# A change to a kernel

A Trainium2 kernel in raw Bass. Each change is traced through the code before it is run; then its result is given, and at the end why.

## The inputs

From the reference program:

~~~python
kernel_name = 'mk_gnn_ffn_d4_gnn_r16_9f5d5f'
~~~

The reference program's inputs, by name, type and shape:

~~~text
x: float32 [625, 768]
src: int32 [10000]
dst: int32 [10000]
edge_type_3: int32 [10000]
node_type_3: int32 [625]
L0_gnn_t: float32 []
L0_gnn_W1: float32 [768, 1536]
L0_gnn_b1: float32 [1536]
L0_gnn_bn_gamma: float32 [1536]
L0_gnn_bn_beta: float32 [1536]
L0_gnn_bn_mean: float32 [1536]
L0_gnn_bn_var: float32 [1536]
L0_gnn_W2: float32 [1536, 768]
L0_gnn_b2: float32 [768]
L0_ffn_gate_w: float32 [8, 768]
L0_ffn_w1: float32 [8, 768, 192]
L0_ffn_b1: float32 [8, 192]
L0_ffn_w2: float32 [8, 192, 768]
L0_ffn_b2: float32 [8, 768]
L1_gnn_W1: float32 [768, 768]
L1_gnn_b1: float32 [768]
L1_gnn_W2: float32 [768, 768]
L1_gnn_b2: float32 [768]
L1_ffn_router_w: float32 [8, 768]
L1_ffn_w1: float32 [8, 128, 768]
L1_ffn_w2: float32 [8, 768, 128]
L2_gnn_W1: float32 [1024, 768]
L2_gnn_att_src1: float32 [8, 128]
L2_gnn_att_dst1: float32 [8, 128]
L2_gnn_b1: float32 [1024]
L2_gnn_W2: float32 [768, 1024]
L2_gnn_att_src2: float32 [1, 768]
L2_gnn_att_dst2: float32 [1, 768]
L2_gnn_b2: float32 [768]
L2_ffn_slot_params: float32 [768, 8, 4]
L2_ffn_scale: float32 []
L2_ffn_W_down: float32 [8, 768, 96]
L2_ffn_b_down: float32 [8, 96]
L2_ffn_W_up: float32 [8, 96, 768]
L2_ffn_b_up: float32 [8, 768]
L3_gnn_node_emb: float32 [3, 128]
L3_gnn_w_rel1: float32 [3, 896, 896]
L3_gnn_w_root1: float32 [896, 896]
L3_gnn_b1: float32 [896]
L3_gnn_w_rel2: float32 [3, 896, 768]
L3_gnn_w_root2: float32 [896, 768]
L3_gnn_b2: float32 [768]
L3_gnn_w_rel3: float32 [3, 768, 768]
L3_gnn_w_root3: float32 [768, 768]
L3_gnn_b3: float32 [768]
L3_ffn_gate_w: float32 [8, 768]
L3_ffn_w1: float32 [8, 768, 192]
L3_ffn_b1: float32 [8, 192]
L3_ffn_w2: float32 [8, 192, 768]
L3_ffn_b2: float32 [8, 768]
~~~

## The kernel

This version passes the check below. Parts that the changes do not touch are left out, as marked.

~~~python
import numpy as np
import concourse.bass as bass
import concourse.mybir as mybir
from concourse.alu_op_type import AluOpType as ALU
from contextlib import ExitStack
f32, f32r = mybir.dt.float32, mybir.dt.float32r
bf16, i16, i32, u32 = mybir.dt.bfloat16, mybir.dt.int16, mybir.dt.int32, mybir.dt.uint32
ACT = mybir.ActivationFunctionType
AX = mybir.AxisListType
P = 128
NODES, D = 625, 768
NT, TN = 5, 125
NP = NODES + 1
CH = [(0, 314), (314, 312)]
KD = D // P
# ... lines 16 to 46 left out
HEADS, HEAD_DIM = 8, 128
# ... lines 48 to 50 left out
RING = 3
TURN_LAG = 2
LOW_LAG = 3
# ... lines 54 to 62 stand in the diff
CONSTS = 25
UP_UNITS = dict(g0=12, f0=12, f1=8, f3=12)
DOWN = {
    "g0d": (12, 384, 2, 2), "f0d": (12, 384, 2, 2), "g1a": (6, 384, 2, 2), "g1b": (6, 384, 2, 2),
    "f1d": (8, 384, 2, 2), "g2a": (6, 256, 4, 3), "g2b": (8, 384, 2, 2),
# ... lines 68 to 70 left out
def down_units(key):
    k, _, chunks, per = DOWN[key]
# ... lines 73 to 79 left out
FIRST_UNIT, at = {}, 0
for kind, key in SEQ_A + SEQ_B + SEQ_C:
    FIRST_UNIT[kind, key] = at
# ... lines 83 to 86 left out
COLS, at = {}, 0
# ... lines 88 to 91 left out
    at += n
NCOLS = at
def job_of(s, j):
# ... lines 95 to 107 stand in the diff
        user[b] = sem, value
        groups.append((label, idx))
        closing.append((label, idx))
    def give_back(label, n):
        spare.extend(where[label, i][0] for i in n)
    def turned_behind(label, sem, following, first=0, between=None):
        several(label, NT, sem, first)
# ... lines 115 to 117 left out
        for n in range(NT):
            add(label, NT + n, sem, first + NT + n + 1)
# ... lines 120 to 127 left out
    def several(label, n, sem, first=0, per=1):
        for i in range(n):
            add(label, i, sem, first + (i + 1) * per)
    def several_from(label, first, n, sem):
        for i in range(first, first + n):
            add(label, i, sem, i + 1)
    def sweep(label, before_last=()):
# ... lines 135 to 139 left out
    def ffn(f, tiles):
# ... lines 141 to 152 left out
                add(f + "_cB", j - lag, f + "_weighted", j - lag + 1)
        if f == "f1":
# ... lines 155 to 160 stand in the diff
    sweep("A", (("g0_maxT", 0, "g0_max_read", 1), ("g0_maxB", 0, "g0_maxB_read", 1)))
    for j in range(2 * KD):
# ... lines 163 to 172 left out
    several("g2_foldT", 1, "g2_fold_read")
    several("g1a", 2 * NT, "g1a_read")
# ... lines 175 to 192 stand in the diff
        if h < HEADS:
            several_from("g2p_agg", 2 * h, 2, "g2p_mean")
        if h == 0:
            pairs("g2p_uvT", 2)
        if h:
            several_from("g2p_outT", 2 * (h - 1), 2, "g2p_relu")
# ... lines 199 to 211 stand in the diff
            pairs("g2q_uvB", 0, 4)
        closing.extend(ends)
        give_back("g2b", range(c * NT, (c + 1) * NT))
# ... lines 215 to 242 left out
def families():
# ... lines 244 to 246 left out
        for layer, total in totals:
# ... lines 248 to 254 left out
    for kind in ("aggregated", "centre"):
        family(kind, each("f0 g1 f1 g2 f3", NT))
    for half in ("high", "low"):
        family("T_" + half, each("f0_x f1_x g2_x f2_x g3a_h g3b_h g3c_h f3_x", 2 * NT))
        for layer in "f0_x f1_x g2_x f2_x g3a_h g3b_h g3c_h f3_x".split():
# ... lines 260 to 264 left out
    for layer in "g0_x f0_x f1_x g2_x f2_x g3a_h g3b_h g3c_h f3_x".split():
# ... lines 266 to 269 left out
    for kind, n in (("routed", 1), ("routerT_read", 2), ("shifted", 1), ("exp", 1), ("probs", 1), ("combine", 4),
                    ("cT_pad", 1), ("combineT", NT), ("cpad_clear", 1)):
# ... lines 272 to 287 left out
    family("acc", each("g3a g3b g3c", 2 * NT * FEEDS))
    for kind, a, r in (("hot", 2 * ET, 2 * ET), ("hot_used", ET - SPANS, ET - SPANS), ("rounded", SPANS * NT, R_DRAINS),
# ... lines 290 to 296 stand in the diff
    for kind, n in (("rows_high", 2), ("rows_low", 2), ("colT_read", 2), ("fifth", 1)):
        family(kind, each("g2p g2q", n))
    return table
FAMILY = families()
def network(nc, x_in, edges_in, wa, wb, wc, cols_in, bias_in, rows_in, att_in, scalars_in, w_down_in,
            w_up_in, emb_in, types_in, w1_in, w2_in, heads_in, out):
    ctx = ExitStack()
    with ctx:
        sems = {}
        def S(event):
            name = FAMILY.get(event, (event, 0))[0]
            if name not in sems:
                sems[name] = ctx.enter_context(nc.semaphore(name))
            return sems[name]
        def E(event, count):
            return S(event), count + FAMILY.get(event, (event, 0))[1]
# ... lines 313 to 316 left out
        def up32(n):
            return -(-n // 32) * 32
# ... lines 319 to 324 left out
        def at_(name, shape, dt, off):
            return nc.alloc_sbuf_tensor_at(name, shape, dt, offset=off)
# ... lines 327 to 329 left out
        XT = region(2 * up32(K1 * NP * 4) + 64)
        HT = region(2 * 12 * NP * 4)
        NM = region(2 * NT * D1 * 4)
        xt_lo_off = XT + up32(K1 * NP * 4)
# ... lines 334 to 350 left out
        src_hot = at_("src_hot", [P, OSLOTS, NODES], bf16, XT)
        dst_hot = at_("dst_hot", [P, OSLOTS, CH[0][1]], bf16, XT + up32(OSLOTS * NODES * 2))
        msg = at_("msg", [TN, NT, D], f32, xt_lo_off)
        xT_full = at_("xT_full", [P, KD, NP], f32, xt_lo_off)
# ... lines 355 to 362 stand in the diff
        prob_early = [at_(f"prob_early{i}", [TN, NT, NP], f32, (ht_lo_off, HT)[i] + 7488) for i in range(2)]
        uB_early = [at_(f"uB_early{i}", [TN, 2, NP], f32, (ht_lo_off, HT)[i]) for i in range(2)]
        def prob_of(layer, h):
            return prob_early[h] if layer == "g2p" and h < 2 else prob[h % 2]
        def uB_of(layer, h):
            return uB_early[h] if layer == "g2p" and h < 2 else uB[h % 2]
# ... lines 369 to 386 left out
        TSLOTS = 6
        tmp_off = region(TSLOTS * CH[0][1] * 4)
# ... lines 389 to 428 left out
        a_cols, a_src5, a_max = sm(NT * 16), sm(NT * 8), sm(NT * 8)
# ... lines 430 to 433 left out
        emb = at_("emb", [RELS, TYPE_DIM], f32, tmp_off + 3200)
        rows_K = at_("rows_K", [P, NP], f32r, gat_small)
        uvT = [at_(f"uvT{i}", [40, NP], f32r, gat_small + (i + 1) * up32(NP * 4)) for i in range(2)]
        assert gat_small + 3 * up32(NP * 4) <= NM + 2 * NT * D1 * 4
        sel = at_("sel", [P, HEADS, P], f32r, ht_lo_off + 8 * NP * 4)
        uv = [at_(f"uv{i}", [TN, NT, 40], f32r, ht_lo_off + 8 * NP * 4 + 4096 + i * 800) for i in range(2)]
# ... lines 440 to 449 stand in the diff
        f2s = [NM]
        def f2_new(name, shape):
            off = f2s[0]
            f2s[0] += up32(int(np.prod(shape[1:])) * 4)
# ... lines 454 to 476 left out
        rounded = at_("rounded", [TN, NT, HALF], f32, tmp_off)
        assert NT * HALF * 4 <= TSLOTS * CH[0][1] * 4
        parts_off = XT + up32(OSLOTS * (NODES + 2 * HALF) * 2) + 704
        fraction_parts = at_("fraction_parts", [TN, NT, HALF], f32, up32(parts_off))
        assert up32(parts_off) + NT * HALF * 4 <= xt_lo_off
        fraction_sums = at_("fraction_sums", [TN, NT, HALF], f32, HT + 52224)
# ... lines 483 to 489 stand in the diff
        def r_view(buffer, d):
            s0, s1, wide = R_BANKS[d % R_RANKS]
# ... lines 492 to 500 left out
        def await_group(engine, label, i):
            engine.wait_ge(*E("group_closed", CLOSED[label, i] + 1))
# ... lines 503 to 517 left out
        def _(sp):
# ... lines 519 to 522 left out
            def load(first, src, width):
                def body(u, q, k):
                    sp.wait_ge(*E("unit_split", u - RING + 1))
# ... lines 526 to 531 left out
            sp.wait_ge(*E("g2_h2", 2 * NT))
# ... lines 533 to 547 left out
        def _(pool):
# ... lines 549 to 561 left out
            made = 5
            for q in range(4):
                rows = slice(32 * q, 32 * q + 4)
                for kind, a, b, first in ((0, 0, P, True), (1, 0, 64, True), (1, 64, P, False), (2, 0, P, False)):
                    pool.wait_ge(*E("consts", made))
# ... lines 567 to 572 left out
                pool.wait_ge(*E("consts", made))
# ... lines 574 to 576 left out
            pool.wait_ge(*E("consts", made))
            def split(width, before=0):
                def body(u, q, k):
                    pool.wait_ge(*E(f"raw_full{k}", 16 * q + 16))
                    if not (isinstance(u, int) and u < RING):
                        pool.wait_ge(*E("unit_used", u - RING + 1))
# ... lines 583 to 585 left out
                    pool.tensor_tensor(w_lo[:, k, 0:width], raw[:, k, 0:width], f(w_hi[:, k, 0:width]),
                                       ALU.subtract).then_inc(S("unit_split"), 1)
# ... lines 588 to 591 left out
            for u in range(RING, 2 * RING):
                split(UNIT)(u, u // RING, u % RING)
            pool.wait_ge(*E("g0_bias_full", 16))
# ... lines 595 to 601 stand in the diff
            for i, u in enumerate(range(shared, after)):
                k = u % RING
                pool.wait_ge(*E(f"raw_full{k}", 16 * (u // RING) + 16))
                pool.wait_ge(*E("unit_used", u - RING + 1))
                pool.wait_ge(*E("unit_rounded", i + 1))
                pool.tensor_tensor(w_lo[:, k, 0:UNIT], raw[:, k, 0:UNIT], f(w_hi[:, k, 0:UNIT]),
                                   ALU.subtract).then_inc(S("unit_split"), 1)
# ... lines 609 to 612 left out
        def _(act):
# ... lines 614 to 623 left out
            def tile_high(label, k, n):
                for i, (a, b) in ((2 * n, (0, 4)), (2 * n + 1, (4, k))):
                    await_group(act, label, i)
                    act.activation(xT_hi[:, a:b, n * TN:(n + 1) * TN],
                                   bank(label, i)[:, 0:(b - a) * TN].rearrange("p (k n) -> p k n", n=TN),
                                   ACT.Copy).then_inc(S(label + "_high"), 1)
# ... lines 630 to 632 left out
            def normal_rows(s):
                for n in range(NT + TURN_LAG):
                    if n < NT:
# ... lines 636 to 641 left out
                        if s == "g1":
                            act.wait_ge(*E("g1_xn", n + 1))
                            act.activation(nm_hi[:, n, 0:D], xn_g1[:, n], ACT.Copy).then_inc(S("g1_nodes_high"), 1)
                    if n >= TURN_LAG and s != "g1":
                        tile_high(s + "_xT", KD, n - TURN_LAG)
            def nodes_high(full, width, src, high, before=0):
                for n in range(NT):
                    act.wait_ge(*E(full, before + n + 1))
                    act.activation(nm_hi[:, n, 0:width], src[:, n, 0:width], ACT.Copy).then_inc(S(high), 1)
# ... lines 651 to 726 left out
            def product_high(n):
                act.wait_ge(*E("g0_num_full", n + 1))
                act.activation(nm_hi[:, n, 0:D], msg[:, n], ACT.Copy).then_inc(S("g0_num_high"), 1)
            for n in range(NT):
# ... lines 731 to 735 left out
                act.activation(e_hi[:, n], e_full[n % 2][:], ACT.Copy).then_inc(S("g0_exp_high"), 1)
# ... lines 737 to 743 left out
            act.activation(gates[:, :, 0], cols[:, COLS["f0_gate"][0]:COLS["f3_gate"][1]].rearrange(
                "p (k e) -> p k e", e=EXPERTS), ACT.Copy).then_inc(S("gates_high"), 1)
            def turned_rows():
                act.wait_ge(*E("g0_num_low", NT))
                for i in range(2 * NT):
                    n, (a, b) = i // 2, ((0, 4), (4, KD))[i % 2]
                    await_group(act, "g0_xT", i)
                    act.activation(xT_full[:, a:b, n * TN:(n + 1) * TN],
                                   bank("g0_xT", i)[:, 0:(b - a) * TN].rearrange("p (k n) -> p k n", n=TN),
                                   ACT.Copy).then_inc(S("g0_xT_copied"), 1)
# ... lines 754 to 796 left out
            act.activation(folded_1[:, :, 0:16], bank("g2_foldT", 0)[:, 0:16 * KD].rearrange("p (k c) -> p k c", c=16),
                           ACT.Copy).then_inc(S("g2_fold_high"), 1)
# ... lines 799 to 807 left out
            def rows_high(layer, c):
                c0, cn = CH[c]
# ... lines 810 to 822 stand in the diff
                    act.activation(uvT[half][:, a * TN:b * TN], bank(layer + "_uvT", i)[0:40, 0:(b - a) * TN], ACT.Copy
                                   ).then_inc(S(layer + "_uvT_read"), 1)
            def shifts(layer, h):
                for i in range(4):
                    c0, cn = CH[i % 2]
                    await_group(act, layer + "_uvB", 4 * h + i)
                    act.activation(uB_of(layer, h)[:, i // 2, c0:c0 + cn], bank(layer + "_uvB", 4 * h + i)[0:TN, 0:cn],
                                   ACT.Copy).then_inc(S(layer + "_uvB_read"), 1)
            def powers(layer, h, s):
                made = NT * h + s
                if s == 0:
                    act.wait_ge(*E(layer + "_uvB_read", 4 * h + 4))
                    act.wait_ge(*E(layer + "_fifth", 1))
                    if h >= 4:
                        await_group(act, "g2p_agg", 2 * (h - 2) + 1)
                if made >= 3:
                    act.wait_ge(*E(layer + "_greater", made - 2))
                act.activation(prob_of(layer, h)[:, s], uB_of(layer, h)[:, 0], ACT.Exp, bias=a_cols[0:TN, 16 * s + h:16 * s + h + 1])
                act.activation(lesser[:, made % 3], uB_of(layer, h)[:, 1], ACT.Exp,
                               bias=a_src5[0:TN, 8 * s + h:8 * s + h + 1]).then_inc(S(layer + "_powers"), 1)
            for i in range(4 * NT):
                n, c = i % NT, i // NT
                await_group(act, "g2a", i)
                act.activation(h1[:, n, 2 * c:2 * c + 2, 0:HEAD_DIM],
                               bank("g2a", i)[0:TN, 0:256].rearrange("p (h d) -> p h d", h=2), ACT.Copy
# ... lines 848 to 861 stand in the diff
                    act.wait_ge(*E("unit_used", u - RING + 1))
                    act.activation(w_hi[:, u % RING, 0:UNIT], raw[:, u % RING, 0:UNIT], ACT.Copy
                                   ).then_inc(S("unit_rounded"), 1)
            def head_out(h):
                for i, (a, b) in enumerate(((0, 4), (4, NT))):
                    await_group(act, "g2p_outT", 2 * h + i)
                    if h:
                        act.wait_ge(*E("g2p_low", h))
                    act.activation(head_T[:, a * TN:b * TN], bank("g2p_outT", 2 * h + i)[:, 0:(b - a) * TN],
# ... lines 871 to 883 stand in the diff
                for n in range(NT):
                    await_group(act, "g2b", c * NT + n)
                    act.activation(h2[:, n, 2 + c * 384:2 + (c + 1) * 384], bank("g2b", c * NT + n)[0:TN, 0:384], ACT.Copy
# ... lines 887 to 893 stand in the diff
            for s in range(NT):
                powers("g2q", 0, s)
# ... lines 896 to 911 left out
            act.dma_start(node_type_i[:], types_in.to_broadcast([RELS, NODES])).then_inc(S("types_loaded"), 16)
# ... lines 913 to 977 left out
        def _(dve):
# ... lines 979 to 983 left out
            TT, TS, STT = dve.tensor_tensor, dve.tensor_scalar, dve.scalar_tensor_tensor
# ... lines 985 to 1043 left out
            def clear_pad(name):
                dve.memset(f(xT_hi[:, :, NODES:NP]), 0.0).then_inc(S(name), 1)
                dve.memset(f(xT_lo[:, :, NODES:NP]), 0.0).then_inc(S(name), 1)
# ... lines 1047 to 1059 left out
            def split_destinations():
                link(TS(dst_adds[:], edge[:, 1], float(HALF), None, ALU.is_ge))
                TS(dst_place[:], dst_adds[:], -float(HALF), None, ALU.mult).then_inc(S("dst_split"), 1)
                dve.wait_ge(*E("dst_split", 1))
                TT(dst_place[:], dst_place[:], edge[:, 1], ALU.add).then_inc(S("dst_split"), 1)
                TS(dst_adds[:], dst_adds[:], FRACTION - 1.0, 1.0, ALU.mult, ALU.add).then_inc(S("dst_split"), 1)
# ... lines 1066 to 1069 left out
            def one_hots(label, source, target, during):
                def hot(label, source, t, k):
                    TS(src_hot[0:TN, k], iota[:, 0:NODES], source[:, t:t + 1], None, ALU.is_equal
                       ).then_inc(S(label + "_hot"), 1)
                    TS(dst_hot[0:TN, k], iota[:, 0:HALF + 1], dst_place[:, t:t + 1], dst_adds[:, t:t + 1],
                       ALU.is_equal, ALU.mult).then_inc(S(label + "_hot"), 1)
# ... lines 1076 to 1097 left out
                for span, (first, tiles) in enumerate(zip(SPAN_FIRST, SPAN_TILES)):
                    for t in range(OSLOTS):
                        if span:
                            if t < OSLOTS - 1:
                                dve.wait_ge(*E(label + "_hot_used", first - span + 1 - OSLOTS + t + 1))
# ... lines 1103 to 1108 left out
                    for q in range(1, tiles // OSLOTS):
                        for k in range(OSLOTS):
                            dve.wait_ge(*E(label + "_hot_used", first - span + (q - 1) * OSLOTS + k + 1))
# ... lines 1112 to 1173 left out
            def route(s):
# ... lines 1175 to 1228 left out
                if s != "f1":
                    dve.wait_ge(*E(s + "_rows_split", 1))
                    TS(bias8_signed[:], f(bias8_parts[:]), sign, None, ALU.mult).then_inc(S(s + "_rows_split"), 1)
# ... lines 1232 to 1234 left out
            def clear_before(s, event, count):
                dve.wait_ge(*E(event, count))
                dve.memset(cpad[:], 0.0).then_inc(S(s + "_cpad_clear"), 1)
                dve.memset(f(cT[:, NODES:NP]), 0.0).then_inc(S(s + "_cT_pad"), 1)
                clear_pad(s + "_xT_pad")
            def attention_begin():
                dve.memset(f(sel[:]), 0.0).then_inc(S("sel"), 1)
                dve.wait_ge(*E("sel", 1))
                for q in range(4):
                    at = slice(32 * q, 32 * q + 8)
                    dve.tensor_copy(sel[at], ident[at, at].unsqueeze(2).to_broadcast([8, HEADS, P])).then_inc(S("sel"), 1)
                for half in range(2):
                    dve.memset(f(uv[half][:, :, 8:32]), 0.0).then_inc(S("uv_pads"), 1)
                    dve.memset(f(uvT[half][:, NODES:NP]), 0.0).then_inc(S("uv_pads"), 1)
                dve.memset(f(folded_2[:]), 0.0).then_inc(S("second_folded"), 1)
                dve.wait_ge(*E("second_folded", 2 * HEADS + 1))
# ... lines 1251 to 1253 left out
                dve.wait_ge(*E("g2_masked", 2 * NT))
                dve.tensor_reduce(no_edge[0:TN], maskT[:], AX.X, ALU.max).then_inc(S("no_edge"), 1)
# ... lines 1256 to 1285 left out
            def messages(span, q):
                if (span, q) == (0, 3):
# ... lines 1288 to 1298 left out
                    TS(bn_s, col("bn_var"), 1e-5, None, ALU.add).then_inc(S("bn_var"), 1)
# ... lines 1300 to 1340 left out
            dve.memset(f(xT_hi[:, :, NODES:NP]), 0.0).then_inc(S("g0_xT_pad"), 1)
            dve.wait_ge(*E("g0_num_low", NT))
            dve.memset(xT_full[:, :, NODES:NP], 0.0).then_inc(S("g0_xT_pad"), 1)
# ... lines 1344 to 1390 left out
            def fold_second(kind):
                dve.wait_ge(*E("w2_loaded", 32))
                for k in range(HEADS):
                    made = kind * HEADS + k
                    if made >= 2:
                        dve.wait_ge(*E("second_folded", made - 1))
# ... lines 1397 to 1418 left out
            messages_low("g1b", "g1b_agg", KD)
            await_group(dve, "g1b_agg", 2 * KD - 1)
# ... lines 1421 to 1448 stand in the diff
                    TT(rows_K[64:P, c0:c0 + cn], bank(layer + "_rows", c)[0:64, 0:cn], f(rows_K[0:64, c0:c0 + cn]),
                       ALU.subtract).then_inc(S(layer + "_rows_low"), 1)
            scores = a_cols[0:TN].rearrange("p (n t e) -> p n t e", t=2, e=8)
            def score_columns(layer):
                for i, (a, b) in enumerate(((0, 4), (4, NT))):
# ... lines 1454 to 1459 left out
                TS(v8(a_src5), scores[:, :, 0], 0.2, None, ALU.mult).then_inc(S(layer + "_fifth"), 1)
            def shift_parts(layer, half, heads):
# ... lines 1462 to 1464 left out
                dve.wait_ge(*E(layer + "_max_done", NT * heads))
                link(TT(most, most, no_edge[0:TN].unsqueeze(2).to_broadcast([TN, NT, 4]), ALU.subtract))
                link(TT(most, most, target, ALU.add))
                link(STT(leaky, most, 0.2, most, ALU.mult, ALU.max))
                TT(both[:, :, 0:4], target, leaky, ALU.subtract)
# ... lines 1470 to 1477 stand in the diff
                        dve.wait_ge(*E(layer + "_powers", made + 1))
                        STT(pr[:, s], pr[:, s], 3.0, lesser[:, made % 3], ALU.min, ALU.max
                            ).then_inc(S(layer + "_greater"), 1)
                    if s:
# ... lines 1482 to 1497 stand in the diff
                total = prob8[0:TN, NT * h:NT * h + NT]
                def sums(i):
# ... lines 1500 to 1502 left out
                for i, (a, b) in enumerate(parts):
                    await_group(dve, "g2p_agg", 2 * h + i)
                    TS(total[:, a:b], sums(i)[:, :, HEAD_DIM], 1e-16, None, ALU.add).then_inc(S("g2p_sum"), 1)
# ... lines 1506 to 1509 left out
                for i, (a, b) in enumerate(parts):
                    TT(mean[:, h % 2, a:b], sums(i)[:, :, 0:HEAD_DIM],
                       total[:, a:b].unsqueeze(2).to_broadcast([TN, b - a, HEAD_DIM]), ALU.mult
                       ).then_inc(S("g2p_mean"), 1)
            def head_low(h):
# ... lines 1515 to 1521 stand in the diff
                if h == 3:
                    for half in (hT_hi, hT_lo):
                        dve.memset(f(half[:, 0:HEADS, NODES:NP]), 0.0).then_inc(S("hT_pads"), 1)
                if h >= 3:
                    head_low(h - 3)
            rows_low("g2q")
# ... lines 1528 to 1533 left out
            await_group(dve, "g2p_agg", 2 * HEADS - 1)
# ... lines 1535 to 1573 left out
            for n in range(NT):
                TS(xn[:, n], xn[:, n], sum8[0:TN, n:n + 1], None, ALU.mult).then_inc(S("f2_unit"), 1)
# ... lines 1576 to 1602 left out
            TS(logitsT[:, 0:NODES], logitsT[:, 0:NODES], row_sum[:], None, ALU.mult).then_inc(S("f2_dispatchT"), 1)
# ... lines 1604 to 1613 left out
            def relation_hot(t):
# ... lines 1615 to 1621 left out
                TS(r_src[0:TN, k], iota[:, 0:NODES], edge[:, 0, t:t + 1], None, ALU.is_equal).then_inc(S("R_hot"), 1)
# ... lines 1623 to 1632 left out
            TS(type_hot[:], node_type_i[:], rel_index[0:RELS], None, ALU.is_equal).then_inc(S("type_hot"), 1)
# ... lines 1634 to 1762 left out
        def _(pe):
            def open_bank(label, i):
                b, user = WHERE[label, i]
                if user:
                    pe.wait_ge(*E(*user))
                return banks[b]
            closed = [0]
            def close(ins, label, i):
                assert CLOSED[label, i] == closed[0], (label, i)
                closed[0] += 1
                ins.then_inc(S("group_closed"), 1)
# ... lines 1774 to 1793 left out
            def up(s, j):
# ... lines 1795 to 1797 left out
                if c == 0:
                    pe.wait_ge(*E("unit_split", u + 1))
# ... lines 1800 to 1805 left out
                if c:
                    pe.drain().then_inc(S("unit_used"), 1)
            def down(key, label, lhs_hi, lhs_lo, ready, feed=0, seed=None, after=None, tile_ready=None, turn=None,
                     beside=None):
                kt, cw, chunks, per = DOWN[key]
                for c in range(chunks):
# ... lines 1812 to 1814 left out
                    for k, n in order:
                        u, pos = divmod(feed * kt * chunks + c * kt + k, per)
                        u += FIRST_UNIT["d", key]
                        w = slice(pos * cw, (pos + 1) * cw)
                        if pos == 0 and n == 0:
                            pe.wait_ge(*E("unit_split", u + 1))
# ... lines 1821 to 1834 left out
                        if pos == per - 1 and n == NT - 1:
                            if k == kt - 1:
                                last = pe.drain()
                            last.then_inc(S("unit_used"), 1)
# ... lines 1839 to 1847 left out
            def gather(label, k, counts_of, nodes, needed):
                for j in range(2 * k):
                    ft, (c0, cn) = j // 2, CH[j % 2]
                    dst = open_bank(label, j)
                    for half in (nm_hi, nm_lo):
                        for s in range(NT):
                            if needed(j, s):
                                pe.wait_ge(*E(nodes + ("_high" if half is nm_hi else "_low"), needed(j, s)))
# ... lines 1856 to 1893 left out
            def expert_layer(s, tiles, gate):
# ... lines 1895 to 1905 left out
                for j in range(jobs + EXPERT_LAG):
# ... lines 1907 to 1929 left out
                    if j >= EXPERT_LAG:
                        i = j - EXPERT_LAG
                        m, (c0, cn) = i // 2, CH[i % 2]
                        q, kind = (m // 3, m % 3) if tiles == 12 else (m // 2, 2 * (m % 2))
# ... lines 1934 to 2020 left out
            def score_rows(layer, c, folded, hi, lo, k):
                c0, cn = CH[c]
                dst = open_bank(layer + "_rows", c)
# ... lines 2024 to 2026 left out
                close(last, layer + "_rows", c)
            def source_broadcast(layer, h):
# ... lines 2029 to 2038 stand in the diff
                    for n in range(a, b):
                        last = pe.transpose(dst[0:TN, (n - a) * P:(n - a + 1) * P], f(rows_K[:, n * TN:(n + 1) * TN]),
                                            ident[:])
                    close(last, layer + "_colT", i)
            def shift_rows(layer, half):
                pe.wait_ge(*E(layer + "_uv", half + 1))
# ... lines 2045 to 2049 left out
            def shift_broadcast(layer, h):
                pe.wait_ge(*E(layer + "_uvT_read", 2 * (h // 4) + 2))
                for i in range(4):
                    c0, cn = CH[i % 2]
                    dst = open_bank(layer + "_uvB", 4 * h + i)
                    close(pe.matmul(dst[0:TN, 0:cn], sel[0:40, 4 * (i // 2) + h % 4, 0:TN], uvT[h // 4][:, c0:c0 + cn],
                                    start=True, stop=True), layer + "_uvB", 4 * h + i)
            pe.wait_ge(*E("g2_xT_pad", 2))
            pe.wait_ge(*E("fold_pads", 3))
            pe.wait_ge(*E("g2_fold_read", 1))
            pe.wait_ge(*E("sel", 5))
# ... lines 2061 to 2086 stand in the diff
                    for h in SOURCES_AT.get(i, ()):
                        source_broadcast("g2p", h)
                    if i == COLUMNS_AT:
                        score_columns("g2p")
                    if i == SHIFTS_AT:
# ... lines 2092 to 2122 left out
            def last_scores(c, k):
                if (c, k) == LAST_ROWS:
                    pe.wait_ge(*E("g2p_low", HEADS))
# ... lines 2126 to 2135 left out
            down("g2b", "g2b", hT_hi, hT_lo, lambda k: pe.wait_ge(*E("g2p_low", k + 1)), beside=last_scores)
            pe.wait_ge(*E("g2_h2", NT))
            pe.wait_ge(*E("h2_ones", 1))
            for i in range(2 * NT):
                n, c = i % NT, i // NT
                at = slice(386 * c, 386 + 384 * c)
                if i == NT:
                    pe.wait_ge(*E("g2_h2", 2 * NT))
# ... lines 2144 to 2236 left out
            for key, k, ready in (("g3a", K1, "g3_xn"), ("g3b", K1, "g3b_nodes"), ("g3c", KD, "g3c_nodes")):
# ... lines 2238 to 2248 left out
                for r in range(RELS):
# ... lines 2250 to 2253 left out
                    first = 2 * k * r
                    down(key, f"{key}_rel{r}", xT_hi, xT_lo,
                         lambda t: pe.wait_ge(*E(key + "_low", first + 2 * t + 2)), feed=r + 1,
# ... lines 2257 to 2264 left out
def down_slices(w, key):
    k, cw, chunks, per = DOWN[key]
# ... lines 2267 to 2269 left out
def laid_out(i):
# ... lines 2271 to 2301 left out
    def pairs(v):
        return v.reshape(4, 2, D)[:, [0, 0, 1, 1, 0, 1]].reshape(-1, D)
# ... lines 2304 to 2332 left out
~~~

## The check

Each version is built for the chip and then run in the instruction-level simulator with its race detector on. The run must end, and the outputs must be finite and agree with the reference within bounds. A version can fail by a data race, a semaphore race, a deadlock, NaN or inf, wrong values, a read of memory that it has not written, or a refusal by the build. The simulator fills memory that was never written with NaN and refuses most reads of bytes that still belong to an earlier tile.

## Change 1, to the kernel above

~~~diff
--- before.py
+++ after.py
@@ -54,9 +54,11 @@
 SMALL = 608
 EXPERT_LAG = 5
 ROWS_AT = {1: 0, 2: 1}
-SOURCES_AT = {3: (0, 1), 5: (2,), 7: (3,), 9: (4,), 11: (5,), 13: (6,), 16: (7,)}
-COLUMNS_AT, SHIFTS_AT, FIRST_SHIFT, NEXT_SHIFT = 4, 11, 13, 17
-ROUNDED_AT = {4: (3, 4), 9: (5, 6), 14: (7,)}
+SOURCES_AT = {3: (0, 1), 5: (2,), 7: (3,), 8: (4,), 10: (5,), 12: (6,), 14: (7,)}
+COLUMNS_AT, SHIFTS_AT, FIRST_SHIFT, NEXT_SHIFT = 4, 10, 11, 15
+ROUNDED_AT = {3: (3,), 4: (4,), 8: (5,), 9: (6,)}
+HALF_ROWS, LATER_ROWS = 314, 312
+SOURCE_BANKS = ((4, 5), (6, 7))
 LAST_ROWS, LAST_SOURCES, LAST_SHIFTS, LAST_SHIFT = (0, 4), (0, 6), (1, 1), (1, 3)
 LN_EPS = 1e-5
 FAR = -2.0 ** 100
@@ -95,13 +97,17 @@
     if s == "g0" and j < 6:
         return j % 3, j // 3
     return j // 2, j % 2
+def half_tiles(c):
+    first = [(0, 0), (0, 1), (1, 0), (1, 1)] if c == 0 else [(0, 0), (1, 0), (0, 1), (1, 1)]
+    return first + [(2, 0), (2, 1), (3, 0), (4, 0), (3, 1), (4, 1)]
 def plan_groups():
     groups = []
     where = {}
     closing = []
     spare, user = list(range(8)), {}
-    def add(label, idx, sem, value, held=False):
-        b = spare.pop(0)
+    def add(label, idx, sem, value, held=False, b=None):
+        b = spare[0] if b is None else b
+        spare.remove(b)
         if not held:
             spare.append(b)
         where[label, idx] = b, user.get(b)
@@ -155,6 +161,9 @@
             turned_behind("f1_down", "f1_x", "g2")
         else:
             several(f + "_down", 2 * NT, f + "_x")
+    def sources(layer, h, at):
+        for c in range(2):
+            add(layer + "_asB", 2 * h + c, layer + "_max_done", NT * (h + 1), b=at[c])
     def pairs(label, first=0, n=2):
         for i in range(first, first + n):
             add(label, i, label + "_read", i + 1)
@@ -175,18 +184,30 @@
     several("g1b_agg", 2 * KD, "g1b_low")
     turned_behind("g1b", "g1_x", "f1", between=lambda: several("g2_maskT", 2 * NT, "g2_masked"))
     ffn("f1", 8)
-    for i in range(4 * NT):
-        add("g2a", i, "g2_h1", i + 1)
-        if i in ROWS_AT:
-            add("g2p_rows", ROWS_AT[i], "g2p_rows_low", ROWS_AT[i] + 1)
-        for h in SOURCES_AT.get(i, ()):
-            pairs("g2p_asB", 2 * h)
-        if i == COLUMNS_AT:
-            pairs("g2p_colT")
-        if i == SHIFTS_AT:
-            pairs("g2p_uvT")
-        if i in (FIRST_SHIFT, NEXT_SHIFT):
-            pairs("g2p_uvB", 0 if i == FIRST_SHIFT else 4, 4)
+    for c in range(4):
+        for n, half in half_tiles(c):
+            i = c * NT + n
+            if half == 0:
+                add("g2a", i, "g2_h1", i + 1, held=True)
+                closing.pop()
+                continue
+            closing.append(("g2a", i))
+            give_back("g2a", [i])
+            if i in ROWS_AT:
+                add("g2p_rows", ROWS_AT[i], "g2p_rows_low", ROWS_AT[i] + 1)
+            if i == min(SOURCES_AT):
+                spare = [b for b in spare if b not in (4, 5, 6, 7)]
+            for h in SOURCES_AT.get(i, ()):
+                spare.extend(SOURCE_BANKS[h % 2])
+                sources("g2p", h, SOURCE_BANKS[h % 2])
+                spare = [b for b in spare if b not in (4, 5, 6, 7)]
+            if i == COLUMNS_AT:
+                pairs("g2p_colT")
+            if i == SHIFTS_AT:
+                pairs("g2p_uvT")
+            if i in (FIRST_SHIFT, NEXT_SHIFT):
+                pairs("g2p_uvB", 0 if i == FIRST_SHIFT else 4, 4)
+    spare.extend((4, 5, 6, 7))
     for h in range(HEADS + 1):
         if h + 2 < HEADS:
             pairs("g2p_uvB", 4 * (h + 2), 4)
@@ -199,13 +220,13 @@
     for c in range(2):
         opened = len(closing)
         for n in range(NT):
-            add("g2b", c * NT + n, "g2_h2", c * NT + n + 1, held=True)
+            add("g2b", c * NT + n, "g2_h2", c * NT + n + 1, held=True, b=n)
         ends = closing[opened:]
         del closing[opened:]
         if c == 0:
             for i in range(2):
                 add("g2q_rows", i, "g2q_rows_low", i + 1)
-            pairs("g2q_asB")
+            sources("g2q", 0, SOURCE_BANKS[1])
             pairs("g2q_colT")
         else:
             pairs("g2q_uvT")
@@ -290,7 +311,7 @@
                        ("whole", NT, R_RANKS), ("settled", SPANS * NT, R_DRAINS), ("counts_ready", NT, R_RANKS),
                        ("fraction", LASTS, R_RANKS)):
         family(kind, [("A", a), ("R", r)])
-    for kind, n in (("asB_read", 2), ("max_done", NT), ("uvB_read", 4), ("greater", NT), ("powers", NT), ("prob", NT)):
+    for kind, n in (("max_done", NT), ("uvB_read", 4), ("greater", NT), ("powers", NT), ("prob", NT)):
         family(kind, [("g2p", n * HEADS), ("g2q", n)])
     for kind, n in (("uvT_read", 2), ("uv", 1)):
         family(kind, [("g2p", 2 * n), ("g2q", n)])
@@ -355,8 +376,8 @@
         HD = HEAD_DIM + 2
         h1 = at_("h1", [TN, NT, HEADS, HD], f32, NM)
         mask_off = NM + NT * HEADS * HD * 4
-        maskT = at_("maskT", [TN, NT, NP], bf16, mask_off)
-        gat_small = mask_off + up32(NT * NP * 2)
+        maskT = at_("maskT", [TN, NT, 2 * HALF_ROWS], bf16, mask_off)
+        gat_small = mask_off + up32(NT * 2 * HALF_ROWS * 2)
         h2 = at_("h2", [TN, NT, 2 + D], f32, NM)
         prob = [at_(f"prob{i}", [TN, NT, NP], f32, XT + i * up32(NT * NP * 4)) for i in range(2)]
         uB = [at_(f"uB{i}", [TN, 2, NP], f32, XT + 2 * up32(NT * NP * 4) + i * up32(2 * NP * 4)) for i in range(2)]
@@ -440,10 +461,10 @@
         w1_last = at_("w1_last", [P, 2, D], f32, tmp_off)
         att_1 = at_("att_1", [P, HEADS, 2 * HEADS], f32, tmp_off + 6144)
         fold_T = at_("fold_T", [2 * HEADS, D], f32, HT + 52224)
-        asB = at_("asB", [TN, 2, NP], f32, tmp_off)
         mean = at_("mean", [TN, 2, NT, HEAD_DIM], f32, tmp_off)
-        edge_scores = [at_("edge_scores0", [TN, NP], f32, xt_lo_off + up32(KD * NP * 4)),
-                       at_("edge_scores1", [TN, NP], f32, tmp_off + up32(2 * NP * 4))]
+        lead = KD * NP - KD * NP // 8 * 8
+        edge_scores = [at_(f"edge_scores{i}", [TN, lead + 2 * HALF_ROWS], f32, (xt_lo_off, XT)[i] + (KD * NP - lead) * 4)
+                       [:, lead:].rearrange("p (t c) -> p t c", t=2) for i in range(2)]
         head_T = at_("head_T", [P, NODES], f32, ht_lo_off + 8 * NP * 4 + 4096 + 1632)
         e_full = [at_(f"e_full{i}", [TN, D], f32, HT + 46080 + i * 3072) for i in range(2)]
         logits = at_("logits", [TN, NT, D], f32, HT + 15360)
@@ -483,7 +504,9 @@
         dst_place = at_("dst_place", [TN, ET], f32, XT + up32(OSLOTS * (NODES + 2 * HALF) * 2) + 64)
         dst_adds = at_("dst_adds", [TN, ET], f32, XT + up32(OSLOTS * (NODES + 2 * HALF) * 2) + 64 + 320)
         type_hot = at_("type_hot", [RELS, NODES], f32, tmp_off + 3712)
-        banks = [ctx.enter_context(nc.psum_tensor(f"bank{b}", [P, 512], f32)) for b in range(8)]
+        banks = [ctx.enter_context(nc.psum_tensor(f"bank{b}", [P, 512], f32)) for b in range(4)]
+        sources_in = [ctx.enter_context(nc.psum_tensor(f"banks{a}{b}", [P, 2, 512], f32)) for a, b in SOURCE_BANKS]
+        banks += [pair[:, c] for pair in sources_in for c in range(2)]
         block = ctx.enter_context(nc.Block())
         def bank(label, i):
             return banks[WHERE[label, i][0]]
@@ -595,7 +618,7 @@
             for n in range(NT):
                 pool.wait_ge(*E("g0_doubled", n + 1))
                 pool.tensor_tensor(x[0:TN, n], x[0:TN, n], bias[0:TN, 0:D], ALU.add).then_inc(S("g0_residual"), 1)
-            shared = FIRST_UNIT["d", "g2a"] + ROUNDED_AT[4][0]
+            shared = FIRST_UNIT["d", "g2a"] + min(ROUNDED_AT.values())[0]
             n_shared = sum(len(units) for units in ROUNDED_AT.values())
             after = shared + n_shared
             ring_units(pool, 2 * RING, shared - 2 * RING, split(UNIT))
@@ -810,13 +833,6 @@
                 await_group(act, layer + "_rows", c)
                 act.activation(rows_K[0:64, c0:c0 + cn], bank(layer + "_rows", c)[0:64, 0:cn], ACT.Copy
                                ).then_inc(S(layer + "_rows_high"), 1)
-            def source_rows(layer, h):
-                for c, (c0, cn) in enumerate(CH):
-                    await_group(act, layer + "_asB", 2 * h + c)
-                    if h >= 2:
-                        act.wait_ge(*E(layer + "_max_done", NT * (h - 1)))
-                    act.activation(asB[:, h % 2, c0:c0 + cn], bank(layer + "_asB", 2 * h + c)[0:TN, 0:cn],
-                                   ACT.Copy).then_inc(S(layer + "_asB_read"), 1)
             def shift_rows(layer, half):
                 for i, (a, b) in ((2 * half, (0, 4)), (2 * half + 1, (4, NT))):
                     await_group(act, layer + "_uvT", i)
@@ -848,14 +864,14 @@
                                ).then_inc(S("g2_h1"), 1)
                 if i in ROWS_AT:
                     rows_high("g2p", ROWS_AT[i])
-                for h in SOURCES_AT.get(i, ()):
-                    source_rows("g2p", h)
                 if i == SHIFTS_AT:
                     shift_rows("g2p", 0)
-                if i == FIRST_SHIFT:
-                    shifts("g2p", 0)
+                if i in (FIRST_SHIFT, NEXT_SHIFT):
+                    shifts("g2p", 0 if i == FIRST_SHIFT else 1)
                 if FIRST_SHIFT <= i < FIRST_SHIFT + NT:
                     powers("g2p", 0, i - FIRST_SHIFT)
+                if i > NEXT_SHIFT:
+                    powers("g2p", 1, i - NEXT_SHIFT - 1)
                 for r in ROUNDED_AT.get(i, ()):
                     u = FIRST_UNIT["d", "g2a"] + r
                     act.wait_ge(*E(f"raw_full{u % RING}", 16 * (u // RING) + 16))
@@ -871,13 +887,14 @@
                                    ACT.Relu, bias=col("g2_b1", h)).then_inc(S("g2p_relu"), 1)
                 act.wait_ge(*E("g2p_relu", 2 * h + 2))
                 act.activation(hT_hi[:, h, 0:NODES], head_T[:], ACT.Copy).then_inc(S("g2p_high"), 1)
-            for h in range(1, HEADS + 3):
+            powers("g2p", 1, NT - 1)
+            for h in range(2, HEADS + 3):
                 if h < HEADS:
                     shifts("g2p", h)
+                    for s in range(NT):
+                        powers("g2p", h, s)
                     if h == 2:
                         shift_rows("g2p", 1)
-                    for s in range(NT):
-                        powers("g2p", h, s)
                 if h >= 3:
                     head_out(h - 3)
             def second_rows(c):
@@ -887,7 +904,6 @@
                                    ).then_inc(S("g2_h2"), 1)
             for c in range(2):
                 rows_high("g2q", c)
-            source_rows("g2q", 0)
             second_rows(0)
             shift_rows("g2q", 0)
             shifts("g2q", 0)
@@ -1421,28 +1437,37 @@
             for s in range(NT):
                 at = slice(s * TN, (s + 1) * TN)
                 TT(adj[:, s, at], f(adj[:, s, at]), ident[0:TN, 0:TN], ALU.subtract).then_inc(S("no_self_loops"), 1)
-            dve.memset(maskT[:, :, NODES:NP], FAR)
+            dve.memset(maskT[:, :, 2 * HALF_ROWS - 1:2 * HALF_ROWS], FAR)
             def edge_mask():
                 for i in range(2 * NT):
                     d, (a, b) = i // 2, ((0, 4), (4, NT))[i % 2]
                     await_group(dve, "g2_maskT", i)
-                    TS(maskT[:, d, a * TN:b * TN], bank("g2_maskT", i)[0:TN, 0:(b - a) * TN], 0.0, FAR,
-                       ALU.is_equal, ALU.mult).then_inc(S("g2_masked"), 1)
+                    later = HALF_ROWS - LATER_ROWS
+                    if a == 0:
+                        TS(maskT[:, d, 0:HALF_ROWS], bank("g2_maskT", i)[0:TN, 0:HALF_ROWS], 0.0, FAR,
+                           ALU.is_equal, ALU.mult)
+                    lead = max(LATER_ROWS - a * TN, 0)
+                    TS(maskT[:, d, later + a * TN + lead:later + b * TN], bank("g2_maskT", i)[0:TN, lead:(b - a) * TN],
+                       0.0, FAR, ALU.is_equal, ALU.mult).then_inc(S("g2_masked"), 1)
             clear_before("f1", "g1b_low", 2 * KD)
             add_to_nodes("g1", "g1b", dinv, edge_mask, normal_tile("f1"))
             expert_layer("f1", 8, normal_tile("g2"))
             for n in range(NT - LOW_LAG, NT):
                 turned_low("g2", n)
             dve.memset(h1[:, :, :, HEAD_DIM:HD], 1.0).then_inc(S("h1_ones"), 1)
+            def greatest_score(layer, h, d):
+                made = NT * h + d
+                if made >= 2:
+                    dve.wait_ge(*E(layer + "_max_done", made - 1))
+                dve.tensor_tensor_reduce(edge_scores[made % 2], sources_of(layer, h)[0:TN, :, 0:HALF_ROWS],
+                                         maskT[:, d].rearrange("p (t c) -> p t c", t=2), 1.0, -3e38, ALU.add, ALU.max,
+                                         a_max[0:TN, 8 * d + h:8 * d + h + 1]).then_inc(S(layer + "_max_done"), 1)
             def greatest_scores(layer, h):
-                dve.wait_ge(*E(layer + "_asB_read", 2 * h + 2))
+                await_group(dve, layer + "_asB", 2 * h + 1)
                 for d in range(NT):
-                    made = NT * h + d
-                    if made >= 2:
-                        dve.wait_ge(*E(layer + "_max_done", made - 1))
-                    dve.tensor_tensor_reduce(edge_scores[made % 2][:], asB[:, h % 2], maskT[:, d], 1.0, -3e38,
-                                             ALU.add, ALU.max, a_max[0:TN, 8 * d + h:8 * d + h + 1]
-                                             ).then_inc(S(layer + "_max_done"), 1)
+                    greatest_score(layer, h, d)
+            def sources_of(layer, h):
+                return sources_in[h % 2] if layer == "g2p" else sources_in[1]
             def rows_low(layer):
                 for c, (c0, cn) in enumerate(CH):
                     dve.wait_ge(*E(layer + "_rows_high", c + 1))
@@ -1470,8 +1495,10 @@
                 link(STT(both[:, :, 4:8], target, 0.2, leaky, ALU.mult, ALU.subtract))
                 link(dve.tensor_copy(uv[half][:, :, 0:8], both))
                 TT(uv[half][:, :, 32:40], both, f(uv[half][:, :, 0:8]), ALU.subtract).then_inc(S(layer + "_uv"), 1)
-            def weights_of_edges(layer, h):
+            def weights_of_edges(layer, h, beside=None):
                 pr = prob_of(layer, h)
+                if beside is not None:
+                    await_group(dve, layer + "_asB", 2 * beside + 1)
                 for s in range(NT + 1):
                     made = NT * h + s
                     if s < NT:
@@ -1482,16 +1509,18 @@
                         dve.wait_ge(*E(layer + "_greater", made))
                         STT(pr[:, s - 1], pr[:, s - 1], 3.0, f(adj[:, s - 1]), ALU.min, ALU.mult
                             ).then_inc(S(layer + "_prob"), 1)
+                    if beside is not None and s < NT:
+                        greatest_score(layer, beside, s)
             rows_low("g2p")
             dve.wait_ge(*E("no_edge", 1))
-            for h in range(HEADS):
+            for h in range(HEADS - 2):
                 greatest_scores("g2p", h)
                 if h == 1:
                     score_columns("g2p")
                 if h == 3:
                     shift_parts("g2p", 0, 4)
-                if h == 5:
-                    weights_of_edges("g2p", 0)
+            for h in range(2):
+                weights_of_edges("g2p", h, beside=HEADS - 2 + h)
             shift_parts("g2p", 1, HEADS)
             def head_mean(h):
                 parts = ((0, 3), (3, NT))
@@ -1515,7 +1544,7 @@
                 dve.wait_ge(*E("g2p_high", h + 1))
                 TT(hT_lo[:, h, 0:NODES], head_T[:], f(hT_hi[:, h, 0:NODES]), ALU.subtract).then_inc(S("g2p_low"), 1)
             for h in range(HEADS + 3):
-                if 0 < h < HEADS:
+                if 1 < h < HEADS:
                     weights_of_edges("g2p", h)
                 if 1 <= h <= HEADS:
                     head_mean(h - 1)
@@ -2029,10 +2058,11 @@
                 if h == 0:
                     pe.wait_ge(*E(layer + "_rows_high", 2))
                     pe.wait_ge(*E(layer + "_rows_low", 2))
-                for c, (c0, cn) in enumerate(CH):
+                for c in range(2):
+                    c0 = c * LATER_ROWS
                     dst = open_bank(layer + "_asB", 2 * h + c)
-                    close(pe.matmul(dst[0:TN, 0:cn], sel[:, h, 0:TN], rows_K[:, c0:c0 + cn], start=True, stop=True),
-                          layer + "_asB", 2 * h + c)
+                    close(pe.matmul(dst[0:TN, 0:HALF_ROWS], sel[:, h, 0:TN], rows_K[:, c0:c0 + HALF_ROWS],
+                                    start=True, stop=True), layer + "_asB", 2 * h + c)
             def score_columns(layer):
                 for i, (a, b) in enumerate(((0, 4), (4, NT))):
                     dst = open_bank(layer + "_colT", i)
@@ -2061,26 +2091,31 @@
             pe.wait_ge(*E("uv_pads", 4))
             kt, cw, chunks, per = DOWN["g2a"]
             for c in range(chunks):
-                for n in range(NT):
+                opened = {}
+                for n, half in half_tiles(c):
                     i = c * NT + n
-                    if c == 0:
-                        pe.wait_ge(*E("g2_xT_low", 2 * n + 2))
-                    dst = open_bank("g2a", i)
+                    if half == 0:
+                        if c == 0:
+                            pe.wait_ge(*E("g2_xT_low", 2 * n + 2))
+                        opened[n] = open_bank("g2a", i)
+                    dst = opened[n]
                     at = slice(n * TN, (n + 1) * TN)
-                    for k in range(kt):
-                        u, pos = divmod(c * kt + k, per)
-                        u += FIRST_UNIT["d", "g2a"]
+                    u = 2 * c + half + FIRST_UNIT["d", "g2a"]
+                    if n == 0:
+                        pe.wait_ge(*E("unit_split", u + 1))
+                    for pos in range(per):
+                        k = half * per + pos
                         w = slice(pos * cw, (pos + 1) * cw)
-                        if n == 0 and pos == 0:
-                            pe.wait_ge(*E("unit_split", u + 1))
                         last = three(dst[0:TN, 0:cw], xT_hi[:, k, at], xT_lo[:, k, at], w_hi[:, u % RING, w],
                                      w_lo[:, u % RING, w], k == 0, k == kt - 1)
-                        if k == kt - 1:
-                            close(last, "g2a", i)
-                        if n == NT - 1 and pos == per - 1:
-                            if k == kt - 1:
-                                last = pe.drain()
-                            last.then_inc(S("unit_used"), 1)
+                    if half == 1:
+                        close(last, "g2a", i)
+                    if n == NT - 1:
+                        if half == 1:
+                            last = pe.drain()
+                        last.then_inc(S("unit_used"), 1)
+                    if half == 0:
+                        continue
                     if i in ROWS_AT:
                         pe.wait_ge(*E("g2_xT_low", (6, 2 * NT)[ROWS_AT[i]]))
                         score_rows("g2p", ROWS_AT[i], folded_1, xT_hi, xT_lo, KD)
~~~

### Trace

1. Hunks in order.
 - Constants: `SOURCES_AT`, `SHIFTS_AT`, `FIRST_SHIFT`, `NEXT_SHIFT` move; `ROUNDED_AT` drops unit 7; `SOURCE_BANKS` (4,5),(6,7) are new.
 - Planner: `half_tiles`; `add(b=)`; `sources`; g2a held over two halves; g2b on banks 0-4.
 - Family `asB_read` leaves.
 - SBUF: `maskT` 628 wide, `gat_small` moves, `asB` goes, `edge_scores` move to xT row 6.
 - PSUM: banks 4-7 become two `[P, 2, 512]` tensors.
 - Pool: `shared` from `min(...)`.
 - ACT: `source_rows` goes; head 1 shifts and all its powers but the last move into the g2a loop; `shift_rows("g2p", 1)` follows powers(2).
 - DVE: split mask writes, PSUM scores, heads 6 and 7 interleaved with weights 0 and 1.
 - PE: overlapping source matmuls; g2a by halves.

2. Mask columns. `later` = 2. For a = 0, columns 0:314 come from bank columns 0:314; then `lead` = 312, so 314:502 comes from 312:500, 188 wide on both sides. For a = 4, `lead` = 0, and 502:627 comes from 0:125. The memset covers 627. PE's second half reads `rows_K[:, 312:626]`, whose local column 313 is node 625, and 314 + 313 = 627. Nodes 312 and 313 appear twice, harmless under max, also for `no_edge`.

3. Does the unsignalled first mask TS race? The second TS follows on the same in-order DVE queue and carries `g2_masked`. The Trainium skill's VectorE page says a held pipeline is no visibility fence for a same-engine read, but the read of `maskT` comes after `dve.wait_ge(*E("g2_masked", 2 * NT))`, and the later instruction's increment covers the earlier one in FIFO order. Bank reuse by PE waits on the same increment.

4. Space. `maskT` takes 5·628·2 = 6280, rounded to 6304, against 6272: 32 bytes more. NM then needs 20800 + 6304 + 3·2528 = 34688 against 40·D1. D1 is left out, but `emb` at tmp_off+3200 with `type_hot` at +3712 leaves 512 bytes for a row of `TYPE_DIM`, suggestive of D1 = 896 and 35840 bytes. The printed `assert` would refuse otherwise; growth is small.

5. `edge_scores`: KD·NP = 3756, `lead` = 4, offset 3752·4 = 15008 (32·469). Data lies at 15024..17536, and `xt_lo_off` is XT + up32(17528) = XT + 17536. Copy 1 ends exactly there. Rows 0-5 of xT_hi/xT_lo, which g2a reads with kt = 6, end at 15024, so those rows are not hit.

6. Does copy 1 collide with `prob[1]` (XT+12544..25064)? That is first written by powers(3). powers(3,0) has made = 15 and waits greater 13, which DVE produces in weights(2), after all 40 `max_done`. Copy 0 (XT+32560..35072) overlaps `uB[1]` (XT+30112..35120), written by shifts(3), which on ACT follows powers(2,4), waiting greater 12. Both are ordered. For g2q, DVE reaches the scores after head 7's agg was awaited; `prob[0]` ends at 12520 and `uB[0]` at 30096, clear of both.

7. Operands. in0 is PSUM `[125, 2, 314]` with bank step 512, in1 SBUF bf16, out SBUF fp32: one PSUM input, which the skill's PSUM page allows; its advanced-details page says trn2 may read several banks in one instruction. The accumulator must cover both free dims; the skill does not say otherwise of an accumulator output.

8. PSUM ordering of scores. DVE awaits `2 * h + 1`, so both halves have landed. PE reuses the pair only after `max_done` ≥ NT·(h+1) of its previous head: head 2 waits 5, head 7 waits 30. Pairs alternate, so PE writes 6,7 while DVE reads 4,5.

9. Held g2a banks. With spare s0..s7 at entry: tile 0 takes s0, tile 1 s1, rows s2, tile 2 s3, rows s4, tile 3 s5, tile 4 s6. At i = 3 tile 4 is still held in s6 when banks 4-7 are reserved. Could s6 be one of 4-7? Then sources would wait for `g2_h1` 5 before tile 4 closes, a deadlock. The entry order depends on `sweep` and `ffn`, whose bodies are left out; this cannot be decided here.

10. From i = 4 on, banks 0-3 serve g2a. At i = 15, tile 16 is held, so three banks carry four `uvB` groups; the fourth waits `uvB_read` of the first, which ACT's shifts(1) supplies one at a time. No cycle.

11. Close order. Half 0 pops its closing entry; half 1 appends it, then rows, sources, columns, shifts, as PE does. Second halves ascend 0..4 in every chunk, matching ACT's i order.

12. Units: u = 2c + half. Unit 0 is used at (4,0), ahead of i = 3, so ACT rounds unit 3 there; PE needs it at i = 5. Unit 4 at i = 4 waits unit 1, drained at (4,1). Unit 5 at i = 8 waits unit 2, used at (4,0) of c = 1. Unit 6 at i = 9 waits unit 3. Unit 7 returns to the ring beyond `after`. `shared` = FIRST + 3 with four units, consistent with `unit_rounded`.

13. Waits across engines, head 0: ACT i = 14 runs powers(0,3), waiting greater 1; DVE gets there after asB 13, which PE issues at i = 12 once `max_done` is 25. i = 15: shifts(1) needs PE at i = 15, which needs head 7's sources at i = 14 (`max_done` 30, heads 0-5 done). i = 19: powers(1,3) waits greater 6, DVE's weights(1), needing asB 15 from i = 14. No loop.

14. `shift_rows("g2p", 1)` after powers(2): powers(2,4) waits greater 12, from weights(2) after head_mean(0), needing agg 0. The plan places agg 0 before `uvT` 2 and before head 3's broadcasts. Of the `g2p` broadcasts, only those of heads 4 and up need `uvT_read` 4. This terminates.

15. Removed `asB`: `mean` keeps tmp_off, written by DVE after agg; no reader of `asB` remains printed. For g2b, banks 0-4 are held and 5-7 remain, so g2q sources on 6,7 fit and `sources_of` returns `sources_in[1]`.

16. Weighing: no printed line yields a fault. The riskiest new access is the two-bank PSUM read, closed by `await_group(dve, layer + "_asB", 2 * h + 1)` and by the `max_done` user on reuse. The residual doubt is the hidden bank order at i = 3, which would give a deadlock. The forecast is a pass.

Verdict before the run: it passes the check (chance of passing: 76 in 100).

### Result

The version passed the check. It also gave the right result on a Trainium2 chip.

## Why change 1 passed

A near version failed with a data race:

~~~text
RaceCondition: Single-core race (core 0)
WRITE(w_hi_92) without proper synchronization with prior op WRITE(w_hi_92) which is Pool instruction #197, but this WRITE is only synchronized with Pool instructions through #194.
Prior Instruction I-468 :  PL TensorTensor wait:S[unit_used]>=77 out=[dt.float32r@w_hi_92_set+896:[[2688, 128], [1, 768]]] in=[dt.float32@raw_91_set+896:[[2688, 128], [1, 768]], dt.float32@ones_r_99_set:[[128, 128], [0, 768]]] op=AluOpType.mult  update:S[unit_high]++1
[cut]
~~~

From that version to this one:

~~~diff
--- before.py
+++ after.py
@@ -189,8 +189,9 @@
             i = c * NT + n
             if half == 0:
-                add("g2a", i, "g2_h1", i + 1)
+                add("g2a", i, "g2_h1", i + 1, held=True)
                 closing.pop()
                 continue
             closing.append(("g2a", i))
+            give_back("g2a", [i])
             if i in ROWS_AT:
                 add("g2p_rows", ROWS_AT[i], "g2p_rows_low", ROWS_AT[i] + 1)
@@ -618,5 +619,5 @@
                 pool.wait_ge(*E("g0_doubled", n + 1))
                 pool.tensor_tensor(x[0:TN, n], x[0:TN, n], bias[0:TN, 0:D], ALU.add).then_inc(S("g0_residual"), 1)
-            shared = FIRST_UNIT["d", "g2a"] + ROUNDED_AT[4][0]
+            shared = FIRST_UNIT["d", "g2a"] + min(ROUNDED_AT.values())[0]
             n_shared = sum(len(units) for units in ROUNDED_AT.values())
             after = shared + n_shared
~~~

The easiest break was ownership of a `w_hi` slot. ACT rounds the units in `ROUNDED_AT`, now 3, 4, 5 and 6; Pool rounds the others in `split` and writes only `w_lo` for the shared ones. The handover is `shared = FIRST_UNIT["d", "g2a"] + min(ROUNDED_AT.values())[0]`, offset 3, with four units to offset 7.

The near version kept `ROUNDED_AT[4][0]`. Key 4 once held (3, 4) and now holds (4,), so `shared` became offset 4. `ring_units` then ran one unit too far: Pool rounded unit 3 while ACT wrote the same slot under the same `unit_used` wait, with nothing between the two writers.

The message fits: a Pool TensorTensor multiplying `raw` by ones into `w_hi`, with `update:S[unit_high]`. Its wait of 77 gives u = 79 by `u - RING + 1`, if that semaphore has no family offset; 79 % 3 = 1 is the slot at +896. The second writer is not printed; likely it is ACT's `act.activation(w_hi[:, u % RING, 0:UNIT], ...`. The rule of one writer per slot for each unit is the code's; the checker's is that two writes to one slot be ordered.

The near version also lacked `held=True` and `give_back`; its message says nothing of those, and their separate effect is not run.

The trace in hindsight. The forecast was right. Step 12 decided it: "`shared` = FIRST + 3 with four units, consistent with `unit_rounded`" recounts to units 3 to 6, and that is the count the near version got wrong. Step 16 named the two-bank PSUM read as riskiest, though the near failure was on `w_hi`; that read held too. Step 9 left open, on unseen planner lines, whether tile 4's held bank is one of 4-7; the pass rules out the deadlock it described. Step 4's D1 = 896 was a guess from neighbouring offsets; the build accepted the space. Step 7 rested on the skill saying nothing against an accumulator over two free dims; the check and the chip run accept it.

To carry over. When a schedule table that divides units between two engines is re-keyed, recompute every boundary taken from one of its entries, and check that each ring slot still has one writer per unit.
